# A change to a kernel

A Trainium2 kernel in raw Bass. Each change is traced through the code before it is run; then its result is given, and at the end why.

## The inputs

From the reference program:

~~~python
kernel_name = 'mk_prb_d1_jaxref_r8_866db7'
~~~

The reference program's inputs, by name, type and shape:

~~~text
L0_attn_x: float32 [8, 512, 128]
L0_attn_w_qkv: float32 [128, 3072]
L0_attn_w_out: float32 [1024, 128]
L0_attn_b_out: float32 [128]
L0_attn_logit_scale: float32 [16, 1, 1]
L0_ffn_Wqkv: float32 [6, 128, 3072]
L0_ffn_q_scale: float32 [6, 64]
L0_ffn_k_scale: float32 [6, 64]
L0_ffn_Wo: float32 [6, 1024, 128]
L0_ffn_ln_g: float32 [6, 128]
L0_ffn_ln_b: float32 [6, 128]
L0_ffn_W1: float32 [6, 128, 682]
L0_ffn_b1: float32 [6, 682]
L0_ffn_W2: float32 [6, 341, 128]
L0_ffn_b2: float32 [6, 128]
~~~

## The kernel

This version passes the check below. Parts that the changes do not touch are left out, as marked.

~~~python
from contextlib import ExitStack
import numpy as np
import concourse.bass as bass
from concourse import mybir
P = 128
ALU = mybir.AluOpType
ACT = mybir.ActivationFunctionType
F32 = mybir.dt.float32
I32 = mybir.dt.int32
BF16 = mybir.dt.bfloat16
X = mybir.AxisListType.X
DIM = 128
H, DH = 16, 64
PAIRS = H // 2
INNER = H * DH
WIN = 32
KEYS = 2 * WIN
SEQ = 512
NU = SEQ // P
NW = P // WIN
QK_SCALE = 8.0
MAX_LOG_SCALE = float(np.log(1.0 / 0.01))
NORM_FLOOR = 1e-24
EPS = 1e-5
FH = int(DIM * 4 * 2 / 3)
CH = [P, P, FH - 2 * P]
NC = len(CH)
ONES_ROW = 96
NEG = -1e30
RS = 11
RS_POOL = 12
TILES = H * NU
def build(nc, x_in, consts, a_logit, a_bout, a_wqk, a_wv, a_wo, l_wqk, l_wv, l_wo, l_scale, l_w1, l_w2, l_small, out):
    NB = x_in.shape[0]
    L = l_w1.shape[0]
    NBLK = NB * NU
    x_dram = x_in.rearrange("b (k p) d -> p (b k) d", p=P)
    out_dram = out.rearrange("b (k p) d -> b p k d", p=P)
    with ExitStack() as ctx:
        def sb(name, shape, dt=F32):
            return ctx.enter_context(nc.sbuf_tensor(name, shape, dt))
        credits = {}
        def sem(name, credit=0):
            s = ctx.enter_context(nc.semaphore(name))
            credits[name] = (s, credit)
            return s
        def at(name, n):
            return n + credits[name][1]
# ... lines 49 to 51 left out
        xsT = sb("xsT", [P, WIN + SEQ + 1])
        xdup = sb("xdup", [P, NW, 2, KEYS])
        xw = sb("xw", [P, NU, NW, DIM])
        qk = sb("qk", [P, 2 * INNER])
        sq = sb("sq", [P, 2 * INNER])
        t12 = sb("t12", [P, 4 * INNER])
# ... lines 58 to 74 left out
        onesd = sb("onesd", [P, P])
        ss = sb("ss", [P, 2 * H])
        c15 = sb("c15", [P, 2 * H])
        rn = sb("rn", [P, 2 * H])
        rt = sb("rt", [P, 2 * H])
# ... lines 80 to 84 left out
        st = sb("st", [P, NU, 6])
        agg = sb("agg", [P, NU, 2])
# ... lines 87 to 94 left out
        anm = sb("anm", [P, 4])
        aden = sb("aden", [P, 4])
        ardn = sb("ardn", [P, 4])
        w1 = sb("w1", [P, 2 * FH])
        w1s = sb("w1s", [P, 2 * FH])
        w2 = sb("w2", [P, NC, DIM])
        sm = sb("sm", [P, 2 + 2 * NC])
        b1s = sb("b1s", [P, 2 * NC])
        fh = sb("fh", [P, 2, NC, SEQ])
        ident = cst[:, 0:P]
# ... lines 105 to 114 left out
        qkA, sqA = (qk[:], t1), (sq[:], t2)
        qnA = (qn[:], xw[:].rearrange("p u w d -> p (u w d)"))
        xnT = xsT[:, WIN:WIN + SEQ]
        fin = qk[:, 0:SEQ]
        fT = qk[:, SEQ:2 * SEQ]
        fdg = qk[:, 2 * SEQ:3 * SEQ]
        fd = sq[:, 0:SEQ]
        fsq = sq[:, SEQ:2 * SEQ]
        fxn = sq[:, 2 * SEQ:3 * SEQ]
        fg = t12[:, 0:2 * SEQ].rearrange("p (s c) -> p s c", s=2)
        ps = ctx.enter_context(nc.psum_tensor("ps", [P, 8 * 512], F32))
        def bank(n, w=1):
            return ps[:, 512 * n:512 * (n + w)]
        pool0, pool1, pool2, pool3 = bank(0, 2), bank(2, 2), bank(4, 2), bank(6, 2)
# ... lines 129 to 188 left out
        l_sqq = sem("l_sqq", 1)
        l_sq = sem("l_sq", 1)
        l_ss = sem("l_ss", 1)
        l_rp = sem("l_rp", 2)
# ... lines 193 to 201 left out
        l_sub = sem("l_sub", 2)
# ... lines 203 to 213 left out
        l_x = sem("l_x", 1)
        f_w = sem("f_w")
        f_b = sem("f_b")
        f_bs = sem("f_bs")
        f_in = sem("f_in")
        f_xt = sem("f_xt", 1)
        f_T = sem("f_T")
        f_mu = sem("f_mu")
        f_d = sem("f_d")
        f_sq = sem("f_sq")
        f_var = sem("f_var")
        f_dg = sem("f_dg")
        f_bc = sem("f_bc")
        f_xn = sem("f_xn", 1)
        f_u = sem("f_u", 1)
        f_g = sem("f_g")
        f_h = sem("f_h", 2)
        f_o = sem("f_o", 2)
        f_x = sem("f_x", 2)
        s_fin = sem("s_fin")
        s_out = sem("s_out")
        def keys(odd, u):
            rows = slice(odd * DH, (odd + 1) * DH)
            return (kpad[rows].rearrange("p (a s) c -> p a s c", s=2)[:, :, odd, WIN + u * P:WIN + (u + 1) * P],
                    pool1[rows].rearrange("p (h c) -> p h c", h=PAIRS))
        def layer_blocks(eng, l, turn, after_first=None):
            g0 = l * NBLK
            for c in (-3, -2, -1):
                turn(g0, 0, c, False)
                if c == -3 and after_first:
                    after_first()
            if NB > 1:
                with eng.Fori(0, NB - 1) as b:
                    for c in range(NU):
                        turn(g0 + b * NU, b * NU, c, False)
            for c in range(NU):
                turn(g0 + (NB - 1) * NU, (NB - 1) * NU, c, True)
        def stages(c, last):
            return [c + k >= 0 and (not last or c + k < NU) for k in range(4)]
        def slot(h):
            return h % 2 * PAIRS + h // 2
        def heads(ap, n):
            return ap.rearrange("p (h d) -> p h d", h=n)
        def newton(pool, done, count, root, half, tmp):
            for step in range(RS_POOL):
                to, a, b, op = ((tmp, root, root, ALU.mult), (tmp, tmp, half, ALU.mult),
                                (tmp, c15[:], tmp, ALU.subtract), (root, root, tmp, ALU.mult))[step % 4]
                if step:
                    pool.wait_ge(done, count * RS_POOL + step)
                nc.gpsimd.tensor_tensor(to, a, b, op).then_inc(done, 1)
        def rsqrt(src, dst, tmp, calls, pre, const):
            steps = [0]
            def link(ins):
                steps[0] += 1
                ins.then_inc(s_rs, 1)
                if steps[0] < RS:
                    nc.vector.wait_ge(s_rs, calls * RS + steps[0])
            link(nc.vector.tensor_scalar(src[1], src[0], const, None, pre))
            v = src[1]
            link(nc.vector.tensor_scalar(dst.bitcast(I32), v.bitcast(I32), -0.5, float(0x5F3759DF), ALU.mult, ALU.add))
            for _ in range(3):
                link(nc.vector.scalar_tensor_tensor(out=tmp, in0=dst, scalar=-0.5, in1=dst, op0=ALU.mult, op1=ALU.mult))
                link(nc.vector.tensor_tensor(tmp, tmp, v, ALU.mult))
                link(nc.vector.scalar_tensor_tensor(out=dst, in0=tmp, scalar=1.5, in1=dst, op0=ALU.add, op1=ALU.mult))
        block = ctx.enter_context(nc.Block())
        @block.sync
        def _(sp):
            for s, credit in credits.values():
                if credit:
                    sp.sem_inc(s, credit)
            sp.dma_start(cst[:], consts[:, 0:P + 2 * KEYS]).then_inc(s_ld, 16)
            sp.dma_start(sc[:], a_logit.partition_broadcast(P)).then_inc(s_ld, 16)
            sp.dma_start(boutb[:], a_bout.partition_broadcast(P)).then_inc(s_ld, 16)
            sp.dma_start(tab[:].rearrange("p a b c d -> p (a b c d)"), consts[:, P + 2 * KEYS:]).then_inc(s_ld, 16)
            for b in range(NB):
                sp.dma_start(acc[:, b * SEQ:(b + 1) * SEQ].rearrange("p (k d) -> p k d", k=NU),
                             x_dram[:, b * NU:(b + 1) * NU, :]).then_inc(s_ld, 16)
            def attention_weights(wqk_dram, wv_dram, wo_dram):
                sp.dma_start(wqk[:], wqk_dram).then_inc(s_wa, 16)
                sp.dma_start(wv[:].rearrange("p h d -> p (h d)"), wv_dram).then_inc(s_wa, 16)
                sp.dma_start(wo[:].rearrange("p h d -> p (h d)"), wo_dram).then_inc(s_wa, 16)
            def layer_row(ap, l):
                return ap[bass.ds(l, 1)].rearrange("a p n -> (a p) n")
            def layer_attention_weights(l):
                attention_weights(layer_row(l_wqk, l), layer_row(l_wv, l), layer_row(l_wo, l))
            def ffn_weights(l):
                sp.dma_start(w1[:], layer_row(l_w1, l)).then_inc(s_wf, 16)
                sp.dma_start(w2[:].rearrange("p c d -> p (c d)"), layer_row(l_w2, l)).then_inc(s_wf, 16)
                sp.dma_start(sm[:], layer_row(l_small, l)).then_inc(s_wf, 16)
                sp.dma_start(qks[:].rearrange("p a d -> p (a d)"),
                             l_scale[bass.ds(l, 1)].rearrange("a n -> (a n)").partition_broadcast(P)).then_inc(s_wqs, 16)
            attention_weights(a_wqk, a_wv, a_wo)
            ffn_weights(0)
            sp.wait_ge(a_pj, 2 * NBLK)
            sp.wait_ge(s_m, 1)
            layer_attention_weights(0)
            if L > 1:
                with sp.Fori(1, L) as l:
                    sp.wait_ge(l_pk, l * NBLK)
                    layer_attention_weights(l)
                    sp.wait_ge(f_x, at("f_x", l * NB))
                    ffn_weights(l)
            with sp.Fori(0, NB) as b:
                sp.wait_ge(s_fin, b + 1)
                sp.dma_start(out_dram[bass.ds(b, 1)].rearrange("b p k d -> p (b k) d"),
                             x[:, bass.ds(b * SEQ, SEQ)].rearrange("p (k d) -> p k d", k=NU)).then_inc(s_out, 16)
            sp.wait_ge(s_out, 16 * NB)
        @block.gpsimd
        def _(pool):
            nc.gpsimd.memset(onesd[:], 1.0 / DIM).then_inc(s_avg, 1)
            nc.gpsimd.memset(c15[:], 1.5).then_inc(s_avg, 1)
            pool.wait_ge(s_avg, 2)
            with pool.Fori(0, NB) as b:
                pool.wait_ge(a_xn, b + 1)
                nc.gpsimd.tensor_copy(x[:, bass.ds(b * SEQ, SEQ)], xnn).then_inc(a_xcp, 1)
                for u in range(NU):
                    g = b * NU + u
                    pool.wait_ge(a_gs, g + 1)
                    newton(pool, a_rs, g, arn[:, u % 2], ass[:, u % 2], art[:, u % 2])
            pool.wait_ge(a_acc, at("a_acc", NB))
            nc.gpsimd.memset(xsT[:], 0.0).then_inc(s_zero, 1)
            nc.gpsimd.memset(kpad[:], 0.0).then_inc(s_zero, 1)
            def turn(g, lb, c, last):
                has = stages(c, last)
                if has[2]:
                    n = c + 2
                    pool.wait_ge(l_q, g + (n + 1))
                    pool.wait_ge(l_ss, at("l_ss", g + n))
                    nc.gpsimd.tensor_tensor(sq[:, 0:INNER], qk[:, 0:INNER], qk[:, 0:INNER], ALU.mult).then_inc(l_sqq, 1)
                    for i in range(2):
                        half = slice(i * INNER, (i + 1) * INNER)
                        pool.wait_ge(l_rp, at("l_rp", (g + n) * 2 + (i + 1)))
                        rotated = nc.gpsimd.tensor_tensor(t1[:, half], t1[:, half], t2[:, half], ALU.add)
                    rotated.then_inc(l_rot, 1)
                    pool.wait_ge(l_rot, g + (n + 1))
                    pool.wait_ge(l_gs, g + (n + 1))
                    newton(pool, l_rs, g + n, rn[:], ss[:], rt[:])
                if has[1]:
                    n = c + 1
                    pool.wait_ge(l_rd, g + (n + 1))
                    pool.wait_ge(l_pt, at("l_pt", g + n))
                    nc.gpsimd.tensor_tensor(heads(pn[:], H), heads(es[:], H),
                                            rden[:].unsqueeze(2).to_broadcast([P, H, KEYS]), ALU.mult).then_inc(l_p, 1)
            with pool.Fori(0, L) as l:
                layer_blocks(pool, l, turn)
        @block.scalar
        def _(act):
# ... lines 361 to 368 left out
            def copy_tokens(b):
                act.wait_ge(a_xt, b + 1)
                act.activation(xnT, ps_x, ACT.Copy).then_inc(a_xtsb, 1)
# ... lines 372 to 416 left out
            def windows(u):
                a = xsT[:, u * P:u * P + KEYS]
                return bass.AP(a.tensor, a.offset, [list(a.ap[0]), [WIN, NW], [1, KEYS]])
            def copy_y(count, odd, done_y, copied, src):
                act.wait_ge(done_y, count)
                act.activation(y[:].rearrange("p (a s) (w q) -> p s w a q", s=2, w=NW)[:, odd],
                               src.rearrange("p (w a q) -> p w a q", w=NW, a=PAIRS), ACT.Copy).then_inc(copied, 1)
            def turn(g, lb, c, last):
# ... lines 425 to 453 left out
                if has[2]:
                    n = c + 2
                    act.wait_ge(l_xw, g + (n + 1))
                    act.activation(xw[:, n % NU].rearrange("p w d -> p (w d)"), ps_x, ACT.Copy).then_inc(l_xwsb, 1)
                if has[2]:
                    n = c + 2
                    act.wait_ge(l_k, g + (n + 1))
                    act.wait_ge(l_ss, at("l_ss", g + n))
                    act.activation(sq[:, INNER:2 * INNER], qk[:, INNER:2 * INNER], ACT.Square).then_inc(l_sq, 1)
                if has[0]:
                    copy_y(g + (c + 1), 0, l_y0, l_y0sb, pool2)
                if has[3]:
# ... lines 466 to 469 left out
                    act.activation(xsT[DH:P, WIN + 1 + u * P:WIN + 1 + (u + 1) * P], ps_x[DH:P, 0:P],
                                   ACT.Copy).then_inc(l_xsT, 1)
                    act.wait_ge(l_xsT, g + (n + 1))
                    for twice in range(2):
# ... lines 474 to 477 left out
                if has[1]:
                    n = c + 1
                    act.wait_ge(l_sub, at("l_sub", g + (n + 1)))
                    act.activation(es[:], es[:], ACT.Exp, scale=QK_SCALE).then_inc(l_e, 1)
            def ffn_in(n, b):
                act.wait_ge(f_xt, at("f_xt", n))
                act.activation(fin, x[:, bass.ds(b * SEQ, SEQ)], ACT.Copy).then_inc(f_in, 1)
            def ffn_copy(n):
                act.wait_ge(f_xt, at("f_xt", n + 1))
                act.activation(fT[0:DH, :], bank(0)[0:DH, :], ACT.Copy)
                act.activation(fT[DH:P, 1:SEQ], bank(0)[DH:P, 0:SEQ - 1], ACT.Copy).then_inc(f_T, 1)
            def ffn_square(n):
                act.wait_ge(f_d, n + 1)
                act.activation(fsq, fd, ACT.Square).then_inc(f_sq, 1)
            def ffn_gelu(n, c):
                act.wait_ge(f_u, at("f_u", n * NC + (c + 1)))
                act.wait_ge(f_h, at("f_h", n * NC + (c - 1)))
                act.activation(fg[0:CH[c], c % 2], bank((5, 7, 5)[c])[0:CH[c], :], ACT.Gelu,
                               bias=b1s[0:CH[c], NC + c:NC + c + 1]).then_inc(f_g, 1)
            act.wait_ge(s_zero, 2)
            act.wait_ge(a_xcp, at("a_xcp", NB))
            with act.Fori(0, L) as l:
                act.wait_ge(f_x, at("f_x", l * NB))
                layer_blocks(act, l, turn)
                act.wait_ge(l_rp, at("l_rp", (l + 1) * NBLK * 2))
                act.wait_ge(l_sqq, at("l_sqq", (l + 1) * NBLK))
                act.wait_ge(l_x, at("l_x", l * NBLK + NU))
                ffn_in(l * NB, 0)
                act.wait_ge(f_xt, at("f_xt", l * NB + 1))
                act.activation(fT[DH:P, 0:1], xsT[DH:P, 0:1], ACT.Copy)
                ffn_copy(l * NB)
                act.wait_ge(l_x, at("l_x", (l + 1) * NBLK))
                ffn_in(l * NB + 1, 1)
                ffn_square(l * NB)
                ffn_copy(l * NB + 1)
                ffn_in(l * NB + 2, 2)
                act.wait_ge(f_bs, l + 1)
                def ffn_turn(n, b, ahead):
                    ffn_gelu(n, 0)
                    if ahead >= 1:
                        ffn_square(n + 1)
                    ffn_gelu(n, 1)
                    ffn_gelu(n, 2)
                    if ahead >= 2:
                        ffn_copy(n + 2)
                    if ahead >= 3:
                        ffn_in(n + 3, b + 3)
                with act.Fori(0, NB - 3) as b:
                    ffn_turn(l * NB + b, b, 3)
                for ahead in (2, 1, 0):
                    ffn_turn(l * NB + (NB - 1 - ahead), NB - 1 - ahead, ahead)
        @block.vector
        def _(dve):
            def fold(n):
                dve.wait_ge(s_m, n + 1)
                nc.vector.tensor_copy(mh[:].rearrange("p h d -> p (h d)"), bank(2, 4)).then_inc(s_msb, 1)
            dve.wait_ge(s_ld, 16 * (4 + NB))
            nc.vector.tensor_scalar(sc[:], sc[:], MAX_LOG_SCALE, None, ALU.min).then_inc(s_sc, 1)
            nc.vector.memset(fh[DH:P, :, NC - 1], 0.0).then_inc(s_row, 1)
            dve.wait_ge(s_row, 1)
            nc.vector.memset(fh[ONES_ROW:ONES_ROW + 1, :, NC - 1], 1.0).then_inc(s_row, 1)
            fold(0)
            dve.wait_ge(s_sc, 2)
            with dve.Fori(0, NB) as b:
                for u in range(NU):
                    if u == 0:
                        dve.wait_ge(a_mvc, at("a_mvc", b))
                    stat = nc.vector.bn_stats(st[:, u], acc[:, bass.ds(b * SEQ + u * P, P)])
                stat.then_inc(a_st, 1)
                dve.wait_ge(a_st, b + 1)
                nc.vector.memset(rt[:, 0:NU], 0.0)
                for u in range(NU):
                    stat = nc.vector.bn_aggr(agg[:, u], st[:, u])
                stat.then_inc(a_mv, 1)
                dve.wait_ge(a_mv, at("a_mv", b + 1))
                nc.vector.tensor_copy(mv[:, bass.ds(b * NU, NU)], agg[:]).then_inc(a_mvc, 1)
            dve.wait_ge(a_mvc, at("a_mvc", NB))
            rsqrt((mv[:, :, 1], av[:]), rstd[:], artmp[:], 0, ALU.add, EPS)
            dve.wait_ge(s_rs, RS)
            def normalize_tokens(b):
                tokens = acc[:, bass.ds(b * SEQ, SEQ)]
                dve.wait_ge(a_xcp, at("a_xcp", b))
                nc.vector.tensor_tensor(heads(xnn, NU), heads(tokens, NU),
                                        mv[:, bass.ds(b * NU, NU), 0:1].to_broadcast([P, NU, DIM]), ALU.subtract).then_inc(a_dev, 1)
                dve.wait_ge(a_dev, b + 1)
                nc.vector.tensor_tensor(heads(xnn, NU), heads(xnn, NU),
                                        rstd[:, bass.ds(b * NU, NU)].unsqueeze(2).to_broadcast([P, NU, DIM]),
                                        ALU.mult).then_inc(a_xn, 1)
            def attend(b, more):
                tokens = acc[:, bass.ds(b * SEQ, SEQ)]
                def norms(u):
                    g = b * NU + u
                    half = ass[:, u % 2]
                    dve.wait_ge(a_sq, g + 1)
                    nc.vector.tensor_reduce(half, heads(sqA[u % 2], 2 * H), X, ALU.add).then_inc(a_ss, 1)
                    dve.wait_ge(a_ss, g + 1)
                    nc.vector.tensor_scalar(half, half, NORM_FLOOR, 0.5, ALU.max, ALU.mult).then_inc(a_fl, 1)
                    dve.wait_ge(a_fl, g + 1)
                    nc.vector.tensor_scalar(arn[:, u % 2].bitcast(I32), half.bitcast(I32), -0.5,
                                            float(0x5F3759DF - (1 << 22)), ALU.mult, ALU.add).then_inc(a_gs, 1)
                def normalize(u):
                    g, v = b * NU + u, u % 2
                    dve.wait_ge(a_rs, (g + 1) * RS_POOL)
                    dve.wait_ge(a_t, at("a_t", (g - 1) * 2))
                    nc.vector.tensor_tensor(heads(qnA[v], 2 * H), heads(qkA[v], 2 * H),
                                            arn[:, v].unsqueeze(2).to_broadcast([P, 2 * H, DH]), ALU.mult).then_inc(a_qn, 1)
# ... lines 584 to 614 left out
            FIRST = 1
            def scale_tables(l):
                dve.wait_ge(s_wqs, (l + 1) * 16)
                nc.vector.tensor_tensor(tabl[:, 0].rearrange("p b c d -> p b (c d)"), tab[:, 0].rearrange("p b c d -> p b (c d)"),
                                        qks[:].rearrange("p c d -> p (c d)").unsqueeze(1).to_broadcast([P, NU, 2 * DH]),
                                        ALU.mult)
                for lo, hi in ((0, DH // 2), (DH // 2, 0)):
                    t = nc.vector.tensor_tensor(tabl[:, 1, :, :, lo:lo + DH // 2], tab[:, 1, :, :, lo:lo + DH // 2],
                                                qks[:, :, hi:hi + DH // 2].unsqueeze(1).to_broadcast([P, NU, 2, DH // 2]),
                                                ALU.mult)
                t.then_inc(s_tab, 1)
                dve.wait_ge(s_tab, l + 1)
            def turn(g, lb, c, last):
                has = stages(c, last)
                def odd_keys(n):
                    dve.wait_ge(l_tk, at("l_tk", g + (n + 1)))
                    nc.vector.tensor_copy(*keys(1, n % NU)).then_inc(l_kT2, 1)
# ... lines 632 to 666 left out
                if has[1]:
                    n = c + 1
                    dve.wait_ge(l_e, g + (n + 1))
                    nc.vector.tensor_reduce(den[:], heads(es[:], H), X, ALU.add).then_inc(l_den, 1)
                    dve.wait_ge(l_den, g + (n + 1))
                    nc.vector.reciprocal(rden[:], den[:]).then_inc(l_rd, 1)
                if has[0]:
                    n = c
                    dve.wait_ge(l_o, at("l_o", g + (n + 1)))
                    xb = x[:, bass.ds((lb + n) * DIM, DIM)]
                    nc.vector.tensor_tensor(xb, xb, ps_out[:, 0:DIM], ALU.add).then_inc(l_x, 1)
                if has[2]:
                    n = c + 2
                    dve.wait_ge(l_rs, (g + (n + 1)) * RS_POOL)
                    dve.wait_ge(l_tk, at("l_tk", g + n))
                    nc.vector.tensor_tensor(heads(qn[:], 2 * H), heads(t1, 2 * H),
                                            rn[:].unsqueeze(2).to_broadcast([P, 2 * H, DH]), ALU.mult).then_inc(l_qn, 1)
            def ffn_bias(l):
                dve.wait_ge(s_wf, (l + 1) * 48)
                nc.vector.tensor_scalar(w1s[:], w1[:], sm[:, 0:1], None, ALU.mult).then_inc(f_w, 1)
                dve.wait_ge(f_b, l + 1)
                for half in range(2):
                    c0 = half * NC
                    nc.vector.tensor_tensor(b1s[:, c0:c0 + NC - 1], sm[:, 2 + c0:1 + c0 + NC], bank(1)[:, c0:c0 + NC - 1], ALU.add)
                    last = nc.vector.tensor_tensor(b1s[0:CH[-1], c0 + NC - 1:c0 + NC], sm[0:CH[-1], 1 + c0 + NC:2 + c0 + NC],
                                                   bank(1)[0:CH[-1], c0 + NC - 1:c0 + NC], ALU.add)
                last.then_inc(f_bs, 1)
                dve.wait_ge(f_bs, l + 1)
            def ffn_deviation(n):
                dve.wait_ge(f_mu, n + 1)
                dve.wait_ge(f_xn, at("f_xn", n))
                nc.vector.tensor_tensor(fd, fT, bank(1), ALU.subtract).then_inc(f_d, 1)
            def ffn_rstd(n):
                dve.wait_ge(f_var, n + 1)
                rsqrt((bank(2)[:, 0:NU], ss[:, 0:NU]), rn[:, 0:NU], rt[:, 0:NU], n + FIRST, ALU.add, EPS)
                dve.wait_ge(s_rs, (n + (FIRST + 1)) * RS)
                for k in range(NU):
                    dg = nc.vector.tensor_scalar(fdg[:, k * P:(k + 1) * P], ident, rn[:, k:k + 1], float(DIM),
                                                 ALU.mult, ALU.mult)
                dg.then_inc(f_dg, 1)
            def ffn_norm(n):
                dve.wait_ge(f_bc, n + 1)
                dve.wait_ge(f_u, at("f_u", n * NC))
                nc.vector.tensor_tensor(fxn, fd, bank(3), ALU.mult).then_inc(f_xn, 1)
            def ffn_gate(n, parity, c):
                dve.wait_ge(f_g, n * NC + (c + 1))
                if c == 0:
                    dve.wait_ge(f_o, at("f_o", n - 1))
                nc.vector.scalar_tensor_tensor(out=fh[0:CH[c], parity, c], in0=bank((4, 6, 4)[c])[0:CH[c], :],
                                               scalar=b1s[0:CH[c], c:c + 1], in1=fg[0:CH[c], c % 2],
                                               op0=ALU.add, op1=ALU.mult).then_inc(f_h, 1)
            def ffn_add(n, b):
                dve.wait_ge(f_o, at("f_o", n + 1))
                xb = x[:, bass.ds(b * SEQ, SEQ)]
                nc.vector.tensor_tensor(xb, xb, bank(6), ALU.add).then_inc(f_x, 1)
            with dve.Fori(0, L) as l:
                fold(l + 1)
                scale_tables(l)
                layer_blocks(dve, l, turn)
                n0 = l * NB
                ffn_bias(l)
                ffn_deviation(n0)
                ffn_rstd(n0)
                ffn_norm(n0)
                def ffn_turn(b, parity, first=False, last=False):
                    n = l * NB + b
                    if not last:
                        ffn_deviation(n + 1)
                    ffn_gate(n, parity, 0)
                    ffn_gate(n, parity, 1)
                    if not last:
                        ffn_rstd(n + 1)
                    ffn_gate(n, parity, 2)
                    if not last:
                        ffn_norm(n + 1)
                    if not first:
                        ffn_add(n - 1, b - 1)
                ffn_turn(0, 0, first=True)
                with dve.Fori(0, NB // 2 - 1) as pair:
# ... lines 746 to 748 left out
                ffn_add(l * NB + (NB - 1), NB - 1)
            dve.wait_ge(f_x, at("f_x", L * NB))
            with dve.Fori(0, NB) as b:
                xb = x[:, bass.ds(b * SEQ, SEQ)]
                nc.vector.tensor_tensor(xb, xb, acc[:, bass.ds(b * SEQ, SEQ)], ALU.add).then_inc(s_fin, 1)
        @block.tensor
        def _(pe):
            def fold(n):
                pe.wait_ge(s_wa, (n + 1) * 48)
                for h in range(H):
                    rows = slice(h % 2 * DH, (h % 2 + 1) * DH)
                    to = slot(h)
                    m = nc.tensor.matmul(bank(2 + to // 4)[:, to % 4 * DIM:(to % 4 + 1) * DIM], wv[rows, h // 2], wo[rows, h // 2],
                                         start=True, stop=True)
                m.then_inc(s_m, 1)
            def project(src, i, pool):
                for s in range(2):
                    m = nc.tensor.matmul(pool[:, s * 512:(s + 1) * 512], src,
                                         wqk[:, i * INNER + s * 512:i * INNER + (s + 1) * 512], start=True, stop=True)
                return m
            def transposes(i, pool, src):
                for a in range(PAIRS):
                    t = nc.tensor.transpose(pool[:, a * P:(a + 1) * P], src[:, i * INNER + a * P:i * INNER + (a + 1) * P], ident)
                return t
# ... lines 773 to 778 left out
            def transpose_tokens(b):
                pe.wait_ge(a_xn, b + 1)
                for u in range(NU):
                    t = nc.tensor.transpose(ps_x[:, u * P:(u + 1) * P], xnn[:, u * P:(u + 1) * P], ident)
                t.then_inc(a_xt, 1)
# ... lines 784 to 798 left out
                def scores(n):
                    h, qb = n // NU, n % NU
                    rows = slice(h % 2 * DH, (h % 2 + 1) * DH)
                    if n >= 3:
                        pe.wait_ge(a_e, b * TILES + (n - 2))
                    nc.tensor.matmul(bank(sbank[n % 3]), qTA[rows, h // 2, qb * P:(qb + 1) * P], kTA[rows, h // 2, :],
                                     start=True, stop=True).then_inc(a_s, 1)
# ... lines 806 to 841 left out
            def turn(g, lb, c, last):
# ... lines 843 to 915 left out
                if has[0]:
                    n = c
                    pe.wait_ge(l_y0sb, at("l_y0sb", g + (n + 1)))
                    pe.wait_ge(l_x, at("l_x", g + n))
                    for odd in range(2):
                        if odd:
# ... lines 922 to 925 left out
            def windows_times(odd, n, pool):
                rows = slice(odd * KEYS, (odd + 1) * KEYS)
                for w in range(NW):
                    m = nc.tensor.matmul(pool[:, w * PAIRS * WIN:(w + 1) * PAIRS * WIN], xw[rows, n % NU, w],
                                         pT[rows, :, w * WIN:(w + 1) * WIN], start=True, stop=True)
                return m
            def ffn_transpose(n):
                pe.wait_ge(f_in, n + 1)
                for k in range(NU):
                    t = nc.tensor.transpose(bank(0)[:, k * P:(k + 1) * P], fin[:, k * P:(k + 1) * P], ident)
                t.then_inc(f_xt, 1)
            def ffn_mean(n):
                pe.wait_ge(f_T, n + 1)
                nc.tensor.matmul(bank(1), onesd[:], fT, start=True, stop=True).then_inc(f_mu, 1)
            def ffn_variance(n):
                pe.wait_ge(f_sq, n + 1)
                for k in range(NU):
                    m = nc.tensor.matmul(bank(2)[:, k:k + 1], fsq[:, k * P:(k + 1) * P], onesd[:, 0:1], start=True, stop=True)
                m.then_inc(f_var, 1)
            def ffn_spread(n):
                pe.wait_ge(f_dg, n + 1)
                nc.tensor.matmul(bank(3), onesd[:], fdg, start=True, stop=True).then_inc(f_bc, 1)
            def ffn_up(n, c):
                if c == 0:
                    pe.wait_ge(f_xn, at("f_xn", n + 1))
                elif c == 1:
                    pe.wait_ge(f_x, at("f_x", n - 1))
                else:
                    pe.wait_ge(f_h, at("f_h", n * NC + 1))
                for half in range(2):
                    m = nc.tensor.matmul(bank((4, 6, 4)[c] + half)[0:CH[c], :],
                                         w1s[:, half * FH + c * P:half * FH + c * P + CH[c]], fxn, start=True, stop=True)
                m.then_inc(f_u, 1)
            def ffn_down(n, parity, done):
                pe.wait_ge(f_h, at("f_h", done))
                for k in range(NU):
                    for c in range(NC):
                        rows = P if c < NC - 1 else ONES_ROW + 1
                        m = nc.tensor.matmul(bank(6)[:, k * DIM:(k + 1) * DIM], fh[0:rows, parity, c, k * P:(k + 1) * P],
                                             w2[0:rows, c], start=(c == 0), stop=(c == NC - 1))
                m.then_inc(f_o, 1)
            with pe.Fori(0, L) as l:
                fold(l + 1)
                layer_blocks(pe, l, turn, after_first=lambda: pe.wait_ge(s_msb, l + 2))
                pe.wait_ge(l_sub, at("l_sub", (l + 1) * NBLK))
                ffn_transpose(l * NB)
                pe.wait_ge(l_x, at("l_x", (l + 1) * NBLK))
                pe.wait_ge(s_wf, (l + 1) * 48)
                pe.wait_ge(f_w, l + 1)
# ... lines 975 to 977 left out
                        m = nc.tensor.matmul(bank(1)[0:CH[c], col:col + 1],
                                             w1[:, half * FH + c * P:half * FH + c * P + CH[c]], sm[:, 1:2], start=True, stop=True)
                m.then_inc(f_b, 1)
                pe.wait_ge(f_bs, l + 1)
                ffn_mean(l * NB)
                ffn_transpose(l * NB + 1)
                ffn_variance(l * NB)
                ffn_spread(l * NB)
                def ffn_turn(b, parity, ahead, first=False):
                    n = l * NB + b
                    ffn_up(n, 0)
                    if ahead >= 1:
                        ffn_mean(n + 1)
                    ffn_up(n, 1)
                    if ahead >= 1:
                        ffn_variance(n + 1)
                    ffn_up(n, 2)
                    if ahead >= 2:
                        ffn_transpose(n + 2)
                    if not first:
                        ffn_down(n - 1, 1 - parity, n * NC + 2)
                    if ahead >= 1:
                        ffn_spread(n + 1)
                ffn_turn(0, 0, 2, first=True)
                with pe.Fori(0, NB // 2 - 2) as pair:
                    ffn_turn(pair * 2 + 1, 1, 2)
                    ffn_turn(pair * 2 + 2, 0, 2)
                ffn_turn(NB - 3, 1, 2)
                ffn_turn(NB - 2, 0, 1)
                ffn_turn(NB - 1, 1, 0)
                pe.wait_ge(f_x, at("f_x", l * NB + (NB - 1)))
                ffn_down(l * NB + (NB - 1), 1, (l + 1) * NB * NC)
def constants():
    q = np.arange(P)[:, None]
    key = np.arange(KEYS)[None, :]
    inside = (q % WIN <= key) & (key <= q % WIN + WIN)
    first = inside & ((q >= WIN) | (key >= WIN))
    masks = [np.where(m, 0.0, NEG) for m in (first, inside)]
    half = np.arange(0, DH, 2, dtype=np.float32)
    inv_freq = (np.float32(1.0) / np.float32(10000.0) ** (half / np.float32(DH))).astype(np.float32)
    t = np.arange(SEQ, dtype=np.float32)
    freqs = t[:, None] * inv_freq[None, :]
    freqs = np.concatenate([freqs, freqs], -1)
    base = (half + np.float32(0.4 * DH)) / np.float32(1.4 * DH)
    scale = base[None, :] ** ((t - SEQ // 2) / np.float32(WIN // 2))[:, None]
    scale = np.concatenate([scale, scale], -1)
    sign = np.where(np.arange(DH) < DH // 2, -1.0, 1.0)
    cos, sin = np.cos(freqs), np.sin(freqs) * sign
    tables = np.stack([np.stack([cos * scale, cos / scale], 1), np.stack([sin * scale, sin / scale], 1)])
    tables = tables.reshape(2, NU, P, 2, DH).transpose(2, 0, 1, 3, 4).reshape(P, -1)
    return np.ascontiguousarray(np.concatenate([np.eye(P)] + masks + [tables], 1).astype(np.float32))
def pairs_of_heads(w):
    lead = w.shape[:-2]
    n = w.shape[-1]
    w = w.reshape(*lead, PAIRS, P, n)
    return np.ascontiguousarray(np.moveaxis(w, -3, -2)).reshape(*lead, P, PAIRS * n)
def kernel(**inputs):
# ... lines 1035 to 1039 left out
    L = wqkv.shape[0]
# ... lines 1041 to 1047 left out
    for half in range(2):
# ... lines 1049 to 1069 left out
    aps = {k: nc.dram_tensor(f"in_{k}", v.shape, F32, kind="ExternalInput").ap() for k, v in arrays.items()}
    out = nc.dram_tensor("out_0_dram", x_in.shape, F32, kind="ExternalOutput").ap()
# ... lines 1072 to 1075 left out
~~~

## The check

Each version is built for the chip and then run in the instruction-level simulator with its race detector on. The run must end, and the outputs must be finite and agree with the reference within bounds. A version can fail by a data race, a semaphore race, a deadlock, NaN or inf, wrong values, a read of memory that it has not written, or a refusal by the build. The simulator fills memory that was never written with NaN and refuses most reads of bytes that still belong to an earlier tile. The race detector takes semaphore waits and drains, with what follows from them, as order. Queue order serves between TensorE's matmuls and transposes, except in the row-tile case below; on another engine it does not order a compute instruction's write after an earlier compute instruction's read, whatever the distance. It also counts as data races, when nothing orders them, two engines on one PSUM bank and 32-partition quadrant, reads included; two matmuls from different row tiles of one tiling mode into one bank and quadrant; and two Pool instructions in which different Q7 cores both read or both write the same 16 partitions, the cores being counted from each operand's start partition. A wait on an engine's compute instruction covers its earlier compute instructions. Most reads of SBUF or PSUM bytes last written under another tensor's name are refused, padding included.

## Change 1, to the kernel above

~~~diff
--- before.py
+++ after.py
@@ -95,6 +95,7 @@
         anm = sb("anm", [P, 4])
         aden = sb("aden", [P, 4])
         ardn = sb("ardn", [P, 4])
+        xsh = sb("xsh", [P, NU, DIM])
         w1 = sb("w1", [P, 2 * FH])
         w1s = sb("w1s", [P, 2 * FH])
         w2 = sb("w2", [P, NC, DIM])
@@ -115,11 +116,7 @@
         qkA, sqA = (qk[:], t1), (sq[:], t2)
         qnA = (qn[:], xw[:].rearrange("p u w d -> p (u w d)"))
         xnT = xsT[:, WIN:WIN + SEQ]
-        fin = qk[:, 0:SEQ]
-        fT = qk[:, SEQ:2 * SEQ]
-        fdg = qk[:, 2 * SEQ:3 * SEQ]
-        fd = sq[:, 0:SEQ]
-        fsq = sq[:, SEQ:2 * SEQ]
+        fnt = sq[:, 0:SEQ]
         fxn = sq[:, 2 * SEQ:3 * SEQ]
         fg = t12[:, 0:2 * SEQ].rearrange("p (s c) -> p s c", s=2)
         ps = ctx.enter_context(nc.psum_tensor("ps", [P, 8 * 512], F32))
@@ -215,16 +212,13 @@
         f_w = sem("f_w")
         f_b = sem("f_b")
         f_bs = sem("f_bs")
-        f_in = sem("f_in")
-        f_xt = sem("f_xt", 1)
+        f_zero = sem("f_zero")
+        f_ld = sem("f_ld")
+        f_st = sem("f_st")
+        f_mv = sem("f_mv")
+        f_xn = sem("f_xn", 1)
+        f_xt = sem("f_xt")
         f_T = sem("f_T")
-        f_mu = sem("f_mu")
-        f_d = sem("f_d")
-        f_sq = sem("f_sq")
-        f_var = sem("f_var")
-        f_dg = sem("f_dg")
-        f_bc = sem("f_bc")
-        f_xn = sem("f_xn", 1)
         f_u = sem("f_u", 1)
         f_g = sem("f_g")
         f_h = sem("f_h", 2)
@@ -307,12 +301,26 @@
             sp.wait_ge(a_pj, 2 * NBLK)
             sp.wait_ge(s_m, 1)
             layer_attention_weights(0)
+            def shifted_tokens(l):
+                def load(b):
+                    rows = x[:, bass.ds(b * SEQ, SEQ)].rearrange("p (k d) -> p k d", k=NU)
+                    sp.dma_start(xsh[:, :, 0:DH], rows[:, :, 0:DH]).then_inc(f_ld, 16)
+                    sp.dma_start(xsh[1:P, :, DH:DIM], rows[0:P - 1, :, DH:DIM]).then_inc(f_ld, 16)
+                    sp.dma_start(xsh[0:1, 1:NU, DH:DIM], rows[P - 1:P, 0:NU - 1, DH:DIM]).then_inc(f_ld, 16)
+                sp.wait_ge(l_x, at("l_x", l * NBLK + NU))
+                load(0)
+                with sp.Fori(1, NB) as b:
+                    sp.wait_ge(f_xn, at("f_xn", l * NB + b))
+                    load(b)
+            sp.wait_ge(f_zero, 1)
             if L > 1:
                 with sp.Fori(1, L) as l:
                     sp.wait_ge(l_pk, l * NBLK)
                     layer_attention_weights(l)
+                    shifted_tokens(l - 1)
                     sp.wait_ge(f_x, at("f_x", l * NB))
                     ffn_weights(l)
+            shifted_tokens(L - 1)
             with sp.Fori(0, NB) as b:
                 sp.wait_ge(s_fin, b + 1)
                 sp.dma_start(out_dram[bass.ds(b, 1)].rearrange("b p k d -> p (b k) d"),
@@ -479,53 +487,30 @@
                     n = c + 1
                     act.wait_ge(l_sub, at("l_sub", g + (n + 1)))
                     act.activation(es[:], es[:], ACT.Exp, scale=QK_SCALE).then_inc(l_e, 1)
-            def ffn_in(n, b):
-                act.wait_ge(f_xt, at("f_xt", n))
-                act.activation(fin, x[:, bass.ds(b * SEQ, SEQ)], ACT.Copy).then_inc(f_in, 1)
             def ffn_copy(n):
-                act.wait_ge(f_xt, at("f_xt", n + 1))
-                act.activation(fT[0:DH, :], bank(0)[0:DH, :], ACT.Copy)
-                act.activation(fT[DH:P, 1:SEQ], bank(0)[DH:P, 0:SEQ - 1], ACT.Copy).then_inc(f_T, 1)
-            def ffn_square(n):
-                act.wait_ge(f_d, n + 1)
-                act.activation(fsq, fd, ACT.Square).then_inc(f_sq, 1)
+                act.wait_ge(f_xt, n + 1)
+                act.activation(fxn, bank(0), ACT.Copy).then_inc(f_T, 1)
             def ffn_gelu(n, c):
                 act.wait_ge(f_u, at("f_u", n * NC + (c + 1)))
                 act.wait_ge(f_h, at("f_h", n * NC + (c - 1)))
-                act.activation(fg[0:CH[c], c % 2], bank((5, 7, 5)[c])[0:CH[c], :], ACT.Gelu,
+                act.activation(fg[0:CH[c], c % 2], bank((5, 7, 3)[c])[0:CH[c], :], ACT.Gelu,
                                bias=b1s[0:CH[c], NC + c:NC + c + 1]).then_inc(f_g, 1)
             act.wait_ge(s_zero, 2)
             act.wait_ge(a_xcp, at("a_xcp", NB))
             with act.Fori(0, L) as l:
                 act.wait_ge(f_x, at("f_x", l * NB))
                 layer_blocks(act, l, turn)
-                act.wait_ge(l_rp, at("l_rp", (l + 1) * NBLK * 2))
-                act.wait_ge(l_sqq, at("l_sqq", (l + 1) * NBLK))
-                act.wait_ge(l_x, at("l_x", l * NBLK + NU))
-                ffn_in(l * NB, 0)
-                act.wait_ge(f_xt, at("f_xt", l * NB + 1))
-                act.activation(fT[DH:P, 0:1], xsT[DH:P, 0:1], ACT.Copy)
                 ffn_copy(l * NB)
-                act.wait_ge(l_x, at("l_x", (l + 1) * NBLK))
-                ffn_in(l * NB + 1, 1)
-                ffn_square(l * NB)
-                ffn_copy(l * NB + 1)
-                ffn_in(l * NB + 2, 2)
                 act.wait_ge(f_bs, l + 1)
-                def ffn_turn(n, b, ahead):
+                def ffn_turn(n, more):
                     ffn_gelu(n, 0)
-                    if ahead >= 1:
-                        ffn_square(n + 1)
                     ffn_gelu(n, 1)
                     ffn_gelu(n, 2)
-                    if ahead >= 2:
-                        ffn_copy(n + 2)
-                    if ahead >= 3:
-                        ffn_in(n + 3, b + 3)
-                with act.Fori(0, NB - 3) as b:
-                    ffn_turn(l * NB + b, b, 3)
-                for ahead in (2, 1, 0):
-                    ffn_turn(l * NB + (NB - 1 - ahead), NB - 1 - ahead, ahead)
+                    if more:
+                        ffn_copy(n + 1)
+                with act.Fori(0, NB - 1) as b:
+                    ffn_turn(l * NB + b, True)
+                ffn_turn(l * NB + (NB - 1), False)
         @block.vector
         def _(dve):
             def fold(n):
@@ -533,6 +518,7 @@
                 nc.vector.tensor_copy(mh[:].rearrange("p h d -> p (h d)"), bank(2, 4)).then_inc(s_msb, 1)
             dve.wait_ge(s_ld, 16 * (4 + NB))
             nc.vector.tensor_scalar(sc[:], sc[:], MAX_LOG_SCALE, None, ALU.min).then_inc(s_sc, 1)
+            nc.vector.memset(xsh[0:1, 0, DH:DIM], 0.0).then_inc(f_zero, 1)
             nc.vector.memset(fh[DH:P, :, NC - 1], 0.0).then_inc(s_row, 1)
             dve.wait_ge(s_row, 1)
             nc.vector.memset(fh[ONES_ROW:ONES_ROW + 1, :, NC - 1], 1.0).then_inc(s_row, 1)
@@ -692,53 +678,47 @@
                                                    bank(1)[0:CH[-1], c0 + NC - 1:c0 + NC], ALU.add)
                 last.then_inc(f_bs, 1)
                 dve.wait_ge(f_bs, l + 1)
-            def ffn_deviation(n):
-                dve.wait_ge(f_mu, n + 1)
-                dve.wait_ge(f_xn, at("f_xn", n))
-                nc.vector.tensor_tensor(fd, fT, bank(1), ALU.subtract).then_inc(f_d, 1)
-            def ffn_rstd(n):
-                dve.wait_ge(f_var, n + 1)
-                rsqrt((bank(2)[:, 0:NU], ss[:, 0:NU]), rn[:, 0:NU], rt[:, 0:NU], n + FIRST, ALU.add, EPS)
+            def ffn_norm(n):
+                dve.wait_ge(f_ld, (n + 1) * 48)
+                for k in range(NU):
+                    stat = nc.vector.bn_stats(st[:, k], xsh[:, k])
+                stat.then_inc(f_st, 1)
+                dve.wait_ge(f_st, n + 1)
+                nc.vector.memset(rt[:, 0:NU], 0.0)
+                for k in range(NU):
+                    stat = nc.vector.bn_aggr(agg[:, k], st[:, k])
+                stat.then_inc(f_mv, 1)
+                dve.wait_ge(f_mv, n + 1)
+                rsqrt((agg[:, :, 1], ss[:, 0:NU]), rn[:, 0:NU], rt[:, 0:NU], n + FIRST, ALU.add, EPS)
                 dve.wait_ge(s_rs, (n + (FIRST + 1)) * RS)
+                dve.wait_ge(f_T, n)
                 for k in range(NU):
-                    dg = nc.vector.tensor_scalar(fdg[:, k * P:(k + 1) * P], ident, rn[:, k:k + 1], float(DIM),
-                                                 ALU.mult, ALU.mult)
-                dg.then_inc(f_dg, 1)
-            def ffn_norm(n):
-                dve.wait_ge(f_bc, n + 1)
-                dve.wait_ge(f_u, at("f_u", n * NC))
-                nc.vector.tensor_tensor(fxn, fd, bank(3), ALU.mult).then_inc(f_xn, 1)
+                    norm = nc.vector.tensor_scalar(fnt[:, k * P:(k + 1) * P], xsh[:, k], agg[:, k, 0:1], rn[:, k:k + 1],
+                                                   ALU.subtract, ALU.mult)
+                norm.then_inc(f_xn, 1)
             def ffn_gate(n, parity, c):
                 dve.wait_ge(f_g, n * NC + (c + 1))
                 if c == 0:
                     dve.wait_ge(f_o, at("f_o", n - 1))
-                nc.vector.scalar_tensor_tensor(out=fh[0:CH[c], parity, c], in0=bank((4, 6, 4)[c])[0:CH[c], :],
+                nc.vector.scalar_tensor_tensor(out=fh[0:CH[c], parity, c], in0=bank((4, 6, 2)[c])[0:CH[c], :],
                                                scalar=b1s[0:CH[c], c:c + 1], in1=fg[0:CH[c], c % 2],
                                                op0=ALU.add, op1=ALU.mult).then_inc(f_h, 1)
             def ffn_add(n, b):
                 dve.wait_ge(f_o, at("f_o", n + 1))
                 xb = x[:, bass.ds(b * SEQ, SEQ)]
-                nc.vector.tensor_tensor(xb, xb, bank(6), ALU.add).then_inc(f_x, 1)
+                nc.vector.tensor_tensor(xb, xb, bank(1), ALU.add).then_inc(f_x, 1)
             with dve.Fori(0, L) as l:
                 fold(l + 1)
                 scale_tables(l)
                 layer_blocks(dve, l, turn)
-                n0 = l * NB
+                ffn_norm(l * NB)
                 ffn_bias(l)
-                ffn_deviation(n0)
-                ffn_rstd(n0)
-                ffn_norm(n0)
                 def ffn_turn(b, parity, first=False, last=False):
                     n = l * NB + b
                     if not last:
-                        ffn_deviation(n + 1)
-                    ffn_gate(n, parity, 0)
-                    ffn_gate(n, parity, 1)
-                    if not last:
-                        ffn_rstd(n + 1)
-                    ffn_gate(n, parity, 2)
-                    if not last:
                         ffn_norm(n + 1)
+                    for c in range(NC):
+                        ffn_gate(n, parity, c)
                     if not first:
                         ffn_add(n - 1, b - 1)
                 ffn_turn(0, 0, first=True)
@@ -930,45 +910,30 @@
                                          pT[rows, :, w * WIN:(w + 1) * WIN], start=True, stop=True)
                 return m
             def ffn_transpose(n):
-                pe.wait_ge(f_in, n + 1)
+                pe.wait_ge(f_xn, at("f_xn", n + 1))
                 for k in range(NU):
-                    t = nc.tensor.transpose(bank(0)[:, k * P:(k + 1) * P], fin[:, k * P:(k + 1) * P], ident)
+                    t = nc.tensor.transpose(bank(0)[:, k * P:(k + 1) * P], fnt[:, k * P:(k + 1) * P], ident)
                 t.then_inc(f_xt, 1)
-            def ffn_mean(n):
-                pe.wait_ge(f_T, n + 1)
-                nc.tensor.matmul(bank(1), onesd[:], fT, start=True, stop=True).then_inc(f_mu, 1)
-            def ffn_variance(n):
-                pe.wait_ge(f_sq, n + 1)
-                for k in range(NU):
-                    m = nc.tensor.matmul(bank(2)[:, k:k + 1], fsq[:, k * P:(k + 1) * P], onesd[:, 0:1], start=True, stop=True)
-                m.then_inc(f_var, 1)
-            def ffn_spread(n):
-                pe.wait_ge(f_dg, n + 1)
-                nc.tensor.matmul(bank(3), onesd[:], fdg, start=True, stop=True).then_inc(f_bc, 1)
             def ffn_up(n, c):
                 if c == 0:
-                    pe.wait_ge(f_xn, at("f_xn", n + 1))
-                elif c == 1:
-                    pe.wait_ge(f_x, at("f_x", n - 1))
-                else:
-                    pe.wait_ge(f_h, at("f_h", n * NC + 1))
+                    pe.wait_ge(f_T, n + 1)
+                pe.wait_ge(f_h, at("f_h", (n - 1) * NC + (c + 1)))
                 for half in range(2):
-                    m = nc.tensor.matmul(bank((4, 6, 4)[c] + half)[0:CH[c], :],
+                    m = nc.tensor.matmul(bank((4, 6, 2)[c] + half)[0:CH[c], :],
                                          w1s[:, half * FH + c * P:half * FH + c * P + CH[c]], fxn, start=True, stop=True)
                 m.then_inc(f_u, 1)
             def ffn_down(n, parity, done):
                 pe.wait_ge(f_h, at("f_h", done))
+                pe.wait_ge(f_x, at("f_x", n))
                 for k in range(NU):
                     for c in range(NC):
                         rows = P if c < NC - 1 else ONES_ROW + 1
-                        m = nc.tensor.matmul(bank(6)[:, k * DIM:(k + 1) * DIM], fh[0:rows, parity, c, k * P:(k + 1) * P],
+                        m = nc.tensor.matmul(bank(1)[:, k * DIM:(k + 1) * DIM], fh[0:rows, parity, c, k * P:(k + 1) * P],
                                              w2[0:rows, c], start=(c == 0), stop=(c == NC - 1))
                 m.then_inc(f_o, 1)
             with pe.Fori(0, L) as l:
                 fold(l + 1)
                 layer_blocks(pe, l, turn, after_first=lambda: pe.wait_ge(s_msb, l + 2))
-                pe.wait_ge(l_sub, at("l_sub", (l + 1) * NBLK))
-                ffn_transpose(l * NB)
                 pe.wait_ge(l_x, at("l_x", (l + 1) * NBLK))
                 pe.wait_ge(s_wf, (l + 1) * 48)
                 pe.wait_ge(f_w, l + 1)
@@ -978,34 +943,21 @@
                         m = nc.tensor.matmul(bank(1)[0:CH[c], col:col + 1],
                                              w1[:, half * FH + c * P:half * FH + c * P + CH[c]], sm[:, 1:2], start=True, stop=True)
                 m.then_inc(f_b, 1)
+                ffn_transpose(l * NB)
                 pe.wait_ge(f_bs, l + 1)
-                ffn_mean(l * NB)
-                ffn_transpose(l * NB + 1)
-                ffn_variance(l * NB)
-                ffn_spread(l * NB)
-                def ffn_turn(b, parity, ahead, first=False):
+                def ffn_turn(b, parity, first=False, last=False):
                     n = l * NB + b
-                    ffn_up(n, 0)
-                    if ahead >= 1:
-                        ffn_mean(n + 1)
-                    ffn_up(n, 1)
-                    if ahead >= 1:
-                        ffn_variance(n + 1)
-                    ffn_up(n, 2)
-                    if ahead >= 2:
-                        ffn_transpose(n + 2)
+                    for c in range(NC):
+                        ffn_up(n, c)
+                    if not last:
+                        ffn_transpose(n + 1)
                     if not first:
-                        ffn_down(n - 1, 1 - parity, n * NC + 2)
-                    if ahead >= 1:
-                        ffn_spread(n + 1)
-                ffn_turn(0, 0, 2, first=True)
-                with pe.Fori(0, NB // 2 - 2) as pair:
-                    ffn_turn(pair * 2 + 1, 1, 2)
-                    ffn_turn(pair * 2 + 2, 0, 2)
-                ffn_turn(NB - 3, 1, 2)
-                ffn_turn(NB - 2, 0, 1)
-                ffn_turn(NB - 1, 1, 0)
-                pe.wait_ge(f_x, at("f_x", l * NB + (NB - 1)))
+                        ffn_down(n - 1, 1 - parity, n * NC)
+                ffn_turn(0, 0, first=True)
+                with pe.Fori(0, NB // 2 - 1) as pair:
+                    ffn_turn(pair * 2 + 1, 1)
+                    ffn_turn(pair * 2 + 2, 0)
+                ffn_turn(NB - 1, 1, last=True)
                 ffn_down(l * NB + (NB - 1), 1, (l + 1) * NB * NC)
 def constants():
     q = np.arange(P)[:, None]
~~~

### Trace

1. Hunks in order.
- `xsh`: new SBUF [P, NU, DIM], 2 KiB per partition.
- `fin`, `fT`, `fdg`, `fd`, `fsq` go. `fnt = sq[:, 0:SEQ]` arrives. `fxn` and `fg` keep their bytes.
- Semaphores: `f_in`, `f_mu`, `f_d`, `f_sq`, `f_var`, `f_dg`, `f_bc` go; `f_zero`, `f_ld`, `f_st`, `f_mv` come; `f_xt` loses its credit; `f_xn` keeps credit 1.
- SP: `shifted_tokens`, three DMAs per batch into `xsh`.
- ACT: `ffn_copy` writes `fxn` from bank 0; gelu for c = 2 reads bank 3; the squares, `ffn_in` and the waits on `l_rp`, `l_sqq`, `l_x` go.
- DVE: a memset of the `xsh` corner; `ffn_norm` with bn_stats; the gate for c = 2 reads bank 2; `ffn_add` reads bank 1; in `ffn_turn` the norm moves in front of all three gates.
- PE: `ffn_transpose` reads `fnt`; `ffn_up` has new waits and banks; `ffn_down` writes bank 1; the order of turns is new.

2. Does `xsh` hold the shifted tokens? Token k*128+p sits at `x[p, k]`. Partitions 1..127 take channels 64..127 from p-1 at the same k; partition 0 with k = 1..3 takes partition 127 at k-1; the corner (0, 0) is zeroed by DVE. The three DMAs and the memset cover every byte once. SP waits `f_zero` ≥ 1 before any load, so the corner is also ordered before the first norm through `f_ld`. Values are right.

3. Can `f_ld` be met by the wrong increments? Norm n waits (n+1)*48, which needs all three DMAs of batch n at 16 each. `load(b)` waits `at("f_xn", l*NB + b)`, so norm b-1 has finished reading, and has passed its wait, before the next DMA is issued. Layer l's `load(0)` waits for an `l_x` of that layer, a DVE instruction later than every norm of layer l-1. For b ≥ 1, `x` of batch b is final because norm 0 of the layer runs after `layer_blocks`. `ffn_add(n-1)` touches batch n-1, whose load ended before its norm. Closed.

4. DVE scratch: `agg`, `st`, `rn` are rewritten by norm n+1 after reads by norm n on the same engine. Norm n increments `f_xn`, SP waits on it, the DMA increments `f_ld`, and norm n+1 waits on that, so a chain of semaphores orders them. `rt` memset comes before `bn_aggr`, whose `f_mv` wait covers it. The count `n + FIRST` with RS = 11 is 1+1+9 links, as before. At norm 0, Pool's Newton accesses to `ss`, `rn`, `rt` are covered by the `l_rs` wait in the turns. Closed.

5. `fnt` and `fxn`. Norm n+1 waits `f_T` ≥ n+1, so copy n is done, and with it transposes n that read `fnt`. `ffn_copy(n+1)` follows gelu(n, 2) on ACT, which waited `f_u` for all three ups of n, so `fxn` is free. Closed.

6. PSUM. `ffn_up(n, c)` waits `(n - 1) * NC + (c + 1)` gates, meaning gate (n-1, c) is done, so pairs 4/5, 6/7 and 2/3 are free. `ffn_down(n)` waits for `n` adds, so bank 1 is free; the bias reads of bank 1 end by `f_bs`, which PE awaits. Bank 0 is rewritten by transposes n+1 only after norm n+1, which waited for copy n. Closed.

7. `fh`: the gate at c = 0 waits n-1 downs, so down n-2, of the same parity, is done. Closed.

8. `fg` has two slots, `c % 2`: c = 0 and c = 2 use slot 0, c = 1 uses slot 1. The gelu's guard is unchanged: `act.wait_ge(f_h, at("f_h", n * NC + (c - 1)))`. With credit 2 on both sides, the real count of gates required is 3n+c-1.
- c = 1: 3n gates, so (n-1, 1), the last reader of slot 1, is done.
- c = 2: 3n+1 gates, so (n, 0) is done.
- c = 0: 3n-1 gates, so (n-1, 0) and (n-1, 1) are done. The last reader of slot 0 is (n-1, 2), gate number 3n. The guard does not include it.

9. Does another chain cover gelu(n, 0)? Before the change, `ffn_up(n, 0)` waited for `f_xn` of norm n, and DVE issued that norm after gate (n-1, 2), so the gelu's `f_u` wait carried that order. Now DVE turn n-1 issues norm n first, then `for c in range(NC): ffn_gate(n, parity, c)`. `f_xn`, `f_xt` and `f_T` for batch n therefore lead back to a DVE instruction in front of the gates of n-1.

10. Trace n = 1. DVE turn 0: norm 1, gate (0,0), gate (0,1), gate (0,2). ACT: gelu (0,0), (0,1), (0,2), copy 1, then gelu (1,0). Copy 1 waits `f_xt` ≥ 2, from transposes 1, after norm 1 and up (0,2). Gelu (1,0) waits `f_u` real ≥ 4 and `f_h` real ≥ 2. Up (1,0) waits `f_T` ≥ 2 and `f_h` real ≥ 1. PE before that in turn 0 has no down at all (`first=True`). No wait requires the third gate. Gate (0,2) reads `fg[0:85, 0]` after `f_g` ≥ 3, and gelu (1,0) writes `fg[0:128, 0]`. They overlap on 85 partitions with nothing ordering write after read.

11. Middle trip: down (n-2), issued before up (n, 0), waits (n-1)*3 gates, which is fewer again. The last batch repeats the pattern.

12. Deadlock? Norm n+1 needs copy n, which needs gelu (n-1, 2) and norm n, both already supplied by earlier DVE work. PE's last down needs NB-1 adds, which DVE supplies once the preceding down is done. SP reaches `shifted_tokens(l)` after `f_x` of layer l-1 and `l_pk`. No cycle is visible.

13. Legality: `bn_stats`, `bn_aggr` and a `tensor_scalar` with two fp32 [P, 1] scalars are VectorE work on SBUF; the Trainium skill on VectorE asks only that two pointer scalars share a dtype. DMAs name no PSUM. The left-out parts of attend, kernel and turn do not bear on step 10.

14. Forecast. The one fault found is gelu (n, 0) writing `fg` slot 0 against gate (n-1, 2) reading it. In time the gate may often finish first, while ACT does copy n and PE does up (n, 0), so values may be right; but the detector takes only waits and drains, with what follows from them, as order here, and none exists. A data race is expected, first at n = 1 of the first layer.

Verdict before the run: it fails with a data race (chance of passing: 5 in 100).

### Result

The version failed with a data race.

~~~text
RaceCondition: Single-core race (core 0)
WRITE(t12) without proper synchronization with prior op READ(t12) which is DVE instruction #2876, but this WRITE is only synchronized with DVE instructions through #2875.
Prior Instruction I-4473 : DVE TensorScalarPtr wait:S[f_g]>=R[DVE_tmp_4470] out=[dt.float32@fh_set+1024:[[3072, 85], [1, 512]]] in=[dt.float32@ps_set+1024:[[4096, 85], [1, 512]], dt.float32@b1s_set+2:[[6, 85], [1, 1]], dt.float32@t12_set:[[4096, 85], [1, 512]]] op0=AluOpType.add reverse0=False op1=AluOpType.mult reverse1=False apply_transpose=False is_tensor_scalar_addr=False is_scalar_tensor_tensor=True is_tensor_tensor_scan=False negate_second_output=False  update:S[f_h]++1
Current Instruction I-2513 : ACT Activation wait:S[f_h]>=R[Activation_tmp_2510] out=[dt.float32@t12_set:[[4096, 128], [1, 512]]] in=[dt.float32@ps_set+2560:[[4096, 128], [1, 512]], dt.float32@b1s_set+3:[[6, 128], [1, 1]], 1, 0] func=ActivationFunctionType.Gelu  update:S[f_g]++1
~~~

## Trying a fix

Step 8 found it, with steps 9 and 10 showing that no other chain helps: I-4473, DVE #2876, is the third gate reading `t12`; I-2513 is the first gelu rewriting it, ordered only through #2875. That gelu must wait for `n * NC` real gates.

~~~diff
--- before.py
+++ after.py
@@ -493,5 +493,5 @@
             def ffn_gelu(n, c):
                 act.wait_ge(f_u, at("f_u", n * NC + (c + 1)))
-                act.wait_ge(f_h, at("f_h", n * NC + (c - 1)))
+                act.wait_ge(f_h, at("f_h", n * NC + max(c - 1, 0)))
                 act.activation(fg[0:CH[c], c % 2], bank((5, 7, 3)[c])[0:CH[c], :], ACT.Gelu,
                                bias=b1s[0:CH[c], NC + c:NC + c + 1]).then_inc(f_g, 1)
~~~

For c = 0 the real count rises from 3n-1 to 3n, so gate (n-1, 2) precedes the write; c = 1 and c = 2 keep their counts. That gate needs only gelu (n-1, 2) and norm n, which needs copy n-1; ACT issues both earlier, so no cycle appears. At n = 0 the count is met by the credit. The remaining risk is a second fault at a layer boundary, where left-out turn lines guard bank 1. Chance of passing: 86 in 100.

The patched version passed the check.

The pass confirms that a wait for `n * NC` real gates closes the race, and no hidden second fault showed, the bank 1 risk included, which the forecast rested on left-out lines; the patched version was not run on a chip. The forecast's "needs only" leaves out two waits: norm n also needs the loads of batch n through `f_ld`, which SP issues, and gate (n-1, 0), earlier on DVE, needs down (n-3) through `f_o`. Neither depends on gelu (n, 0), so still no cycle follows. The patch cures the fault with just the missing gate. It gives up the overlap of gelu (n, 0) with gate (n-1, 2). Moving `ffn_norm(n + 1)` back behind the gates would restore the old order, but undo that reordering.

## Why change 1 failed

A write to a reused slot must be ordered after the slot's last reader on another engine, by its own wait or through a chain of others; here that reader is gate (n-1, 2) for slot 0 of `fg`. Before the change, DVE issued `ffn_norm(n + 1)` after `ffn_gate(n, parity, 2)`, and the chain through `f_xn` and `f_u` ordered the gelu.

The rule comes from the code and the message; the overview page of the Trainium skill adds that engines run in parallel and synchronize only through semaphores. A chip could therefore overwrite `fg` too; how often was not measured.

The trace in hindsight. Steps 8 to 10 decided it, and they hold.

Step 12 is false in "Norm n+1 needs copy n, which needs gelu (n-1, 2) and norm n, both already supplied by earlier DVE work": gelu (n-1, 2) needs `f_u`, so PE's ups of n-1 as well, which DVE does not supply. No cycle follows from it. Step 4 gives its chain through `f_xn` for every n, but SP issues the next layer's `load(0)` without waiting for `f_xn` of a layer's last norm; there the `l_x` wait named in step 3 gives the order, so its conclusion stands.

The patched version's pass settles, for the checker, the `xsh` loads and the banks, since the patch leaves those as they were. It raises the gelu's `f_h` wait by one gate at c = 0 and lowers none, so its end without a deadlock speaks for the failing version's waits too. The first batch hit is not printed; n = 1 is likely.

To carry over. When a producer such as `ffn_norm` is moved ahead of the reads that used to precede it, recount the guard of each reused slot against that slot's last reader, since the moved instruction's semaphore may have been what ordered it.
